# A change to a kernel

A Trainium2 kernel in raw Bass. Each change is traced through the code before it is run; then its result is given, and at the end why.

## The inputs

From the reference program:

~~~python
kernel_name = 'mk_pixart_seq_d1_seqx_r2_222b25'
~~~

The reference program's inputs, by name, type and shape:

~~~text
x: float32 [16, 256, 512]
cond_1024: float32 [16, 512]
ctx_1024: float32 [16, 256, 512]
L0_xcond_ln1_w: float32 [1024, 512]
L0_xcond_ln1_b: float32 [1024]
L0_xcond_ln2_w: float32 [1024, 512]
L0_xcond_ln2_b: float32 [1024]
L0_xcond_ln3_w: float32 [1024, 512]
L0_xcond_ln3_b: float32 [1024]
L0_xcond_qkv_w: float32 [1536, 512]
L0_xcond_sa_out_w: float32 [512, 512]
L0_xcond_q_w: float32 [512, 512]
L0_xcond_k_w: float32 [512, 512]
L0_xcond_v_w: float32 [512, 512]
L0_xcond_ca_out_w: float32 [512, 512]
L0_xcond_ffn_w1: float32 [2048, 512]
L0_xcond_ffn_b1: float32 [2048]
L0_xcond_ffn_w2: float32 [512, 2048]
L0_xcond_ffn_b2: float32 [512]
~~~

## The kernel

This version passes the check below. Parts that the changes do not touch are left out, as marked.

~~~python
from contextlib import ExitStack
import concourse.bass as bass
import numpy as np
from concourse import mybir
F32 = mybir.dt.float32
F32R = mybir.dt.float32r
ACT = mybir.ActivationFunctionType
ALU = mybir.AluOpType
AX = mybir.AxisListType
P = 128
EPS = 1e-5
ROPE_BASE = 10000.0
class Queue:
    def __init__(self, sem):
        self.sem, self.count, self.items = sem, 0, []
    def put(self, make, *tickets, signal=True):
        self.items.append((tickets, make, self.sem if signal else None, 1))
        self.count += 1 if signal else 0
        return (self.sem, self.count) if signal else None
    def dma(self, make, slot, *tickets):
        slot.count += 16
        self.items.append((tickets, make, slot.sem, 16))
        return (slot.sem, slot.count)
    def wait(self, *tickets):
        self.items.append((tickets, None, None, 0))
    def play(self, eng):
        reached = {}
        for tickets, make, sem, step in self.items:
            for ticket in tickets:
                if ticket is not None and reached.get(id(ticket[0]), 0) < ticket[1]:
                    eng.wait_ge(ticket[0], ticket[1])
                    reached[id(ticket[0])] = ticket[1]
            if make is not None:
                ins = make(eng)
                if sem is not None:
                    ins.then_inc(sem, step)
class Slot:
    def __init__(self, sem):
        self.sem, self.count = sem, 0
class Pace:
    def __init__(self):
        self.now, self.waiting = 0.0, []
    def later(self, delay, step):
        self.waiting.append((self.now + delay, len(self.waiting), step))
        self.waiting.sort(key=lambda w: w[0])
    def spend(self, us):
        end = self.now + us
        while self.waiting and self.waiting[0][0] <= end:
            due, _, step = self.waiting.pop(0)
            self.now = max(self.now, due)
            step()
        self.now = end
    def flush(self):
        while self.waiting:
            self.spend(max(0.0, self.waiting[0][0] - self.now))
def block_kernel(nc, x, condT, ctxT, lnT, lnb, attnT, w1T, b1, w2T, b2, cos, sin, pick, ident_in, x1, x2, out):
    B, L, D = x.shape
    HALF = cos.shape[1]
    HD = 2 * HALF
    H = D // HD
    F = b1.shape[1] * P
    KC = D // P
    T = L // P
    HG = H // 2
    FC = F // P
    SCALE = float(HD) ** -0.5
    ROWS = 3 * HD
    MROWS = ROWS + 2 * HG
    VW = HD + 1
    OH = 4
    N_ITEMS = 2 * B
    with ExitStack() as whole:
        def sem(name):
            return whole.enter_context(nc.semaphore(name))
        def keep(name, shape, dt=F32):
            return whole.enter_context(nc.sbuf_tensor(name, shape, dt))
        ident = keep("ident", [P, P])
        gb = keep("gb", [P, 3, 2 * KC, B])
        neg_half = keep("neg_half", [P, 4])
        w_hi, w_lo = (keep(f"w_{part}", [P, 4 * KC, D], F32R) for part in ("hi", "lo"))
        pe, act, dve, pool, sp = (Queue(sem(n)) for n in ("pe_done", "act_done", "dve_done", "pool_done", "sp_done"))
        slots = {}
        pace = Pace()
        def slot(name):
            if name not in slots:
                slots[name] = Slot(sem(name))
            return slots[name]
        def run(queues):
            with nc.Block() as block:
                @block.tensor
                def _(eng):
                    pe.play(eng)
                @block.scalar
                def _(eng):
                    act.play(eng)
                @block.vector
                def _(eng):
                    dve.play(eng)
                @block.gpsimd
                def _(eng):
                    pool.play(eng)
                @block.sync
                def _(eng):
                    sp.play(eng)
# ... lines 105 to 107 left out
        EARLY = 3 * KC
        def hidden_row(k):
            c = k // 2
            if k % 2 == 0:
                return (w1T[:, c * P:(c + 1) * P].rearrange("(k p) f -> p k f", p=P),
                        lambda raw: raw.rearrange("p (k f) -> p k f", k=KC))
            return w2T[c * P:(c + 1) * P, :], lambda raw: raw
        with ExitStack() as stage:
            def sb(name, shape, dt=F32):
                return stage.enter_context(nc.sbuf_tensor(name, shape, dt))
            MATS = ("q", "k", "v", "o")
            NW = 4
            w_raw = sb("w_raw", [P, NW, D])
            ln_b = sb("ln_b", [P, 3, 2 * KC])
            cond_sb = sb("cond_sb", [P, KC, B])
# ... lines 123 to 137 left out
            rope_s = sb("rope_s", [P, D])
            rot_hi, rot_lo = ({m: sb(f"{m}_{part}", [P, KC, L], F32R) for m in "qk"} for part in ("hi", "lo"))
            CH = P // HD
            NG = 3
            qT = sb("qT", [MROWS, NG, HG, L], F32R)
            kT = sb("kT", [MROWS, NG, HG, L], F32R)
            NV = 3
            v_sb = [sb(f"v_sb{i}", [P, T, H, VW]) for i in range(NV)]
            neg_max = [sb(f"neg_max{i}", [P, T, HG]) for i in range(2)]
            max_parts = sb("max_parts", [P, T, 2, HG])
            maxT = sb("maxT", [2 * HG, L], F32R)
            NP = 3
            prob = sb("prob", [P, NP, T, L])
            rden = sb("rden", [P, OH, T])
            o_sb = sb("o_sb", [P, T, D])
            o_hi = sb("o_hi", [P, KC, L], F32R)
            o_lo = sb("o_lo", [P, KC, L], F32R)
            def psum(name, n):
                return stage.enter_context(nc.psum_tensor(name, [P, n, 512], F32))
            ps_s = psum("ps_s", 2)
            ps_t = psum("ps_t", 2)
            ps_o = psum("ps_o", 1)
            NB = 3
            ps_g = psum("ps_g", NB)
            GEMM = 3 * KC * 0.216
            SETTLE = 0.6
            loaded_small = {
                "cond": sp.dma(lambda e: e.dma_start(cond_sb[:, :, :], condT.rearrange("(c p) b -> p c b", p=P)), slot("cond_in")),
                "lnb": sp.dma(lambda e: e.dma_start(ln_b[:, :, :], lnb), slot("lnb_in")),
                "ident": sp.dma(lambda e: e.dma_start(ident[:, :], ident_in), slot("ident_in")),
                "pick": sp.dma(lambda e: e.dma_start(pick_sb[ROWS:MROWS, :], pick), slot("pick_in")),
                "cos": sp.dma(lambda e: e.dma_start(cos_sb[:, :, :], cos.rearrange("(t p) d -> p t d", p=P)), slot("cos_in")),
                "sin": sp.dma(lambda e: e.dma_start(sin_sb[:, :, :, :], sin.rearrange("(t p) s d -> p t s d", p=P)), slot("sin_in")),
            }
            last = {}
            free_banks = [(n, None) for n in range(NB)]
            def take_bank():
                return free_banks.pop(0)
            def give_bank(n, reader):
                free_banks.append((n, reader))
            x_loaded, res_loaded, stored = {}, {}, {}
            def load_x(i):
                layer, b = divmod(i, B)
                src = x if layer == 0 else x1
                x_loaded[i] = sp.dma(lambda e: e.dma_start(xn[:, :, :], src[b].rearrange("(t p) d -> p t d", p=P)),
                                     slot("x_in"), last.get("xn_read"), stored.get((layer - 1, b)))
            def load_res(i):
                layer, b = divmod(i, B)
                src = x if layer == 0 else x1
                res_loaded[i] = sp.dma(lambda e: e.dma_start(res[:, :, :], src[b].rearrange("(t p) d -> p t d", p=P)),
                                       slot("res_in"), stored.get(divmod(i - 1, B)), stored.get((layer - 1, b)))
            gb_ready = {}
            def modulation(n):
                s = {}
                def chunk(c):
                    if c == 0:
                        s["bank"] = take_bank()
                    bank, free = s["bank"]
                    r = 2 * (c % (NW // 2))
                    got = sp.dma(lambda e: e.dma_start(w_raw[:, r:r + 2, :].rearrange("p a d -> p (a d)"), lnT[n, c * P:(c + 1) * P, :]),
                                 slot(f"w_raw_in{r}"), *raw_free[r:r + 2])
                    for m in range(2 * KC):
                        row = w_raw[:, r + m // KC, (m % KC) * P:(m % KC + 1) * P]
                        done = pe.put(lambda e, m=m, row=row: e.matmul(
                            ps_g[:, bank, m * B:(m + 1) * B], row, cond_sb[:, c, :], start=c == 0 and m == 0,
                            stop=c == KC - 1, skip_group_check=True),
                            got, loaded_small["cond"], free, signal=m == 2 * KC - 1)
                    raw_free[r:r + 2] = [done, done]
                    if c == KC - 1:
                        added = dve.put(lambda e: e.tensor_tensor(
                            gb[:, n, :, :], ps_g[:, bank, 0:2 * KC * B].rearrange("p (m b) -> p m b", b=B),
                            ln_b[:, n, :].unsqueeze(2).broadcast_to([P, 2 * KC, B]), ALU.add), done, loaded_small["lnb"])
                        give_bank(bank, added)
                        gb_ready[n] = dve.put(lambda e: e.tensor_scalar(
                            gb[:, n, 0:KC, :], gb[:, n, 0:KC, :], 1.0, None, ALU.add), added)
                for c in range(KC):
                    yield 1.0, lambda c=c: chunk(c)
            raw_free = [None] * NW
            raw_turn = [0]
            row_free = [None] * (4 * KC)
            row_ready = {}
            def load_row(name, row, src, view):
                r = raw_turn[0] % NW
                raw_turn[0] += 1
                got = sp.dma(lambda e: e.dma_start(view(w_raw[:, r, :]), src), slot(f"w_raw_in{r}"), raw_free[r])
                def split():
                    hi = act.put(lambda e: e.activation(w_hi[:, row, :], w_raw[:, r, :], ACT.Copy), got, row_free[row])
                    lo = dve.put(lambda e: e.tensor_tensor(
                        w_lo[:, row, :], w_raw[:, r, :], w_hi[:, row, :].bitcast(F32), ALU.subtract), hi)
                    raw_free[r] = lo
                    row_ready[name] = lo
                return split
            rows_to_load = []
            loading = [0]
            def load_rows():
                while rows_to_load and loading[0] < NW:
                    split = load_row(*rows_to_load.pop(0))
                    loading[0] += 1
                    def finish(split=split):
                        split()
                        loading[0] -= 1
                        load_rows()
                    pace.later(2.5, finish)
            def load_weight(layer, m):
                n = MATS.index(m)
                rows_to_load.extend(((layer, m, c), n * KC + c, attnT[layer, n, c * P:(c + 1) * P, :], lambda raw: raw)
                                    for c in range(KC))
                load_rows()
            ones = [dve.put(lambda e, i=i: e.memset(v_sb[i][:, :, :, HD:VW], 1.0)) for i in range(NV)]
            dve.put(lambda e: e.memset(neg_half[:, :], -0.5))
            group_ready = {}
            weighed_last = {}
            v_ready, v_done = {}, {}
            x_ready, ctx_ready = {}, {}
            stacked = {}
            rot_free = {"q": (), "k": ()}
            stacking = []
            rope_turn = [0]
            rope_free = [None, None]
            def norm(i):
                for t in range(T):
                    seen = dve.put(lambda e, t=t: e.bn_stats(stats[:, t, :], xn[:, t, :]), x_loaded[i])
                for t in range(T):
                    agg = dve.put(lambda e, t=t: e.bn_aggr(mv[:, t, :], stats[:, t, :]), seen)
                shifted = dve.put(lambda e: e.tensor_scalar(rstd_in[:, :], mv[:, :, 1], EPS, None, ALU.add), agg)
                root = pool.put(lambda e: e.tensor_tensor(rstd[:, :], rstd_in[:, :], neg_half[:, 0:T], ALU.pow), shifted)
                def scale():
                    for t in range(T):
                        last["xn"] = dve.put(lambda e, t=t: e.tensor_scalar(
                            xn[:, t, :], xn[:, t, :], mv[:, t, 0:1], rstd[:, t:t + 1], ALU.subtract, ALU.mult), root)
                pace.later(2.5, scale)
            def turn_x(i, half):
                layer, b = divmod(i, B)
                n, free = take_bank()
                for c in range(2):
                    for t in range(T):
                        k = 2 * half + c
                        done = pe.put(lambda e, c=c, t=t, k=k: e.transpose(
                            ps_g[:, n, c * L + t * P:c * L + (t + 1) * P], xn[:, t, k * P:(k + 1) * P], ident[:, :]),
                            last["xn"], loaded_small["ident"], free)
                last["xn_read"] = done
                if half == 1 and i + 1 < N_ITEMS:
                    load_x(i + 1)
                for c in range(2):
                    k = 2 * half + c
                    full = act.put(lambda e, c=c, k=k: e.activation(
                        xT[:, k, :], ps_g[:, n, c * L:(c + 1) * L], ACT.Identity,
                        bias=gb[:, layer, KC + k, b:b + 1], scale=gb[:, layer, k, b:b + 1]),
                        done, gb_ready[layer], last.get("xT"))
                give_bank(n, full)
                ks = slice(2 * half, 2 * half + 2)
                hi = act.put(lambda e: e.activation(x_hi[:, ks, :], xT[:, ks, :], ACT.Copy), full, last.get("x_split"))
                def low():
                    done = dve.put(lambda e: e.tensor_tensor(
                        x_lo[:, ks, :], xT[:, ks, :], x_hi[:, ks, :].bitcast(F32), ALU.subtract), hi)
                    x_ready[i, half] = done
                    if layer == 0:
                        ctx_ready[i, half] = done
                    if half == 1:
                        last["xT"] = done
                pace.later(1.5, low)
            def split_ctx(i):
                b = i % B
                full = sp.dma(lambda e: e.dma_start(xT[:, :, :], ctxT[b].rearrange("(c p) l -> p c l", p=P)), slot("ctx_in"),
                              last["xT"])
                pieces = [slice(2 * half, 2 * half + 2) for half in range(2)]
                def split():
                    his = [act.put(lambda e, ks=ks: e.activation(ctx_hi[:, ks, :], xT[:, ks, :], ACT.Copy), full, last.get("ctx_split"))
                           for ks in pieces]
                    def low():
                        for half, (ks, hi) in enumerate(zip(pieces, his)):
                            ctx_ready[i, half] = dve.put(lambda e, ks=ks: e.tensor_tensor(
                                ctx_lo[:, ks, :], xT[:, ks, :], ctx_hi[:, ks, :].bitcast(F32), ALU.subtract), hi)
                        last["xT"] = ctx_ready[i, 1]
                    pace.later(1.0, low)
                pace.later(2.5, split)
            def project(layer, m, t, hi, lo, ready, after):
                row = MATS.index(m) * KC
                s = {}
                def chunk(c):
                    if c == 0:
                        s["bank"] = take_bank()
                    n, free = s["bank"]
                    for j, (a, w) in enumerate(((hi, w_hi), (hi, w_lo), (lo, w_hi))):
                        done = pe.put(lambda e, a=a, w=w, j=j: e.matmul(
                            ps_g[:, n, :], a[:, c, t * P:(t + 1) * P], w[:, row + c, :],
                            start=c == 0 and j == 0, stop=c == KC - 1 and j == 2),
                            ready(c // 2), row_ready[layer, m, c], free, signal=j == 2)
                    row_free[row + c] = done
                    if c == KC - 1:
                        after(n, done)
                for c in range(KC):
                    yield GEMM / KC, lambda c=c: chunk(c), lambda c=c: (layer, m, c) in row_ready
            def rope_and_turn(i, m, t, n, done):
                r = rope_turn[0] % 2
                rope_turn[0] += 1
                turned_out = rope_c[r]
                free_out = rope_free[r]
                assert free_out != "taken"
                rope_free[r] = "taken"
                dve.put(lambda e: e.tensor_tensor(
                    turned_out[:, :].rearrange("p (h d) -> p h d", d=HALF), ps_g[:, n, :].rearrange("p (h d) -> p h d", d=HALF),
                    cos_sb[:, t, :].unsqueeze(1).broadcast_to([P, 2 * H, HALF]), ALU.mult),
                    done, free_out, loaded_small["cos"])
                rotated = dve.put(lambda e: e.tensor_tensor(
                    rope_s[:, :].rearrange("p (h s d) -> p h s d", s=2, d=HALF),
                    ps_g[:, n, :].rearrange("p (h s d) -> p h s d", s=2, d=HALF)[:, :, ::-1, :],
                    sin_sb[:, t, :, :].unsqueeze(1).broadcast_to([P, H, 2, HALF]), ALU.mult),
                    last.get("rope_s"), loaded_small["sin"])
                give_bank(n, rotated)
                total = pool.put(lambda e: e.tensor_tensor(turned_out[:, :], turned_out[:, :], rope_s[:, :], ALU.add), rotated)
                last["rope_s"] = total
                def turn():
                    if i and stacked.get((i - 1, m), 0) < 2:
                        pace.later(0.5, turn)
                        return
                    b, free = take_bank()
                    for c in range(KC):
                        done = pe.put(lambda e, c=c: e.transpose(
                            ps_g[:, b, c * P:(c + 1) * P], turned_out[:, c * P:(c + 1) * P], ident[:, :]),
                            total, free, signal=c == KC - 1)
                    rope_free[r] = done
                    got = ps_g[:, b, :].rearrange("p (c l) -> p c l", l=P)
                    mine = slice(t * P, (t + 1) * P)
                    hi = act.put(lambda e: e.activation(rot_hi[m][:, :, mine], got, ACT.Copy), done, *rot_free[m])
                    lo = dve.put(lambda e: e.tensor_tensor(
                        rot_lo[m][:, :, mine], got, rot_hi[m][:, :, mine].bitcast(F32), ALU.subtract), hi, *rot_free[m])
                    give_bank(b, lo)
                    if t == T - 1:
                        for g in range(2):
                            stack_set(2 * i + g, m, lo)
                pace.later(2.8, turn)
            def stack_set(G, m, ready):
                dst = qT if m == "q" else kT
                parts = (rot_hi, rot_hi, rot_lo) if m == "q" else (rot_hi, rot_lo, rot_hi)
                chunks = slice((G % 2) * HG // CH, (G % 2 + 1) * HG // CH)
                left = [3 * CH]
                def start(j, s):
                    copied = sp.dma(lambda e: e.dma_start(
                        dst[s * HD:(s + 1) * HD, G % NG, j::CH, :].bitcast(F32),
                        parts[s][m][j * HD:(j + 1) * HD, chunks, :].bitcast(F32)),
                        slot(f"stack_{m}{G % 2}"), ready, weighed_last.get(before(G, j)))
                    left[0] -= 1
                    if not left[0]:
                        group_ready.setdefault(G, []).append(copied)
                        rot_free[m] = (*rot_free[m], copied) if G % 2 else (copied,)
                        stacked[G // 2, m] = stacked.get((G // 2, m), 0) + 1
                for j in range(CH):
                    for s in range(3):
                        stacking.append((G, j, lambda j=j, s=s: start(j, s)))
            def before(G, j):
                return (G - NG) * HG + j + HG - CH
            def stack_some(n):
                stacking.sort(key=lambda entry: entry[:2])
                while n and stacking and (stacking[0][0] < NG or before(*stacking[0][:2]) in weighed_last):
                    stacking.pop(0)[2]()
                    n -= 1
            def qk(i, m, t):
                layer = i // B
                if m == "k" and layer:
                    hi, lo, ready = ctx_hi, ctx_lo, lambda half: ctx_ready[i, half]
                else:
                    hi, lo, ready = x_hi, x_lo, lambda half: x_ready[i, half]
                def after(n, done):
                    rope_and_turn(i, m, t, n, done)
                return project(layer, m, t, hi, lo, ready, after)
            def v(i, t):
                layer = i // B
                hi, lo = (ctx_hi, ctx_lo) if layer else (x_hi, x_lo)
                def after(n, done):
                    v_ready[i] = act.put(lambda e: e.activation(
                        v_sb[i % NV][:, t, :, 0:HD], ps_g[:, n, :].rearrange("p (h d) -> p h d", d=HD), ACT.Copy),
                        done, v_done[i - NV] if i >= NV else None)
                    give_bank(n, v_ready[i])
                    last["x_split"] = last["ctx_split"] = done
                return project(layer, "v", t, hi, lo, lambda half: ctx_ready[i, half], after)
            score_reader = [None, None]
            probT_reader = [None, None]
            prob_reader = [None] * NP
            out_reader = [None]
            max_ready = {}
            o_ready, maxes_read, mixed = {}, {}, {}
            def scores(G, j):
                n = j % 2
                ring = G % NG
                for t in range(T):
                    done = pe.put(lambda e, t=t: e.matmul(
                        ps_s[:, n, t * L:(t + 1) * L], qT[0:ROWS, ring, j, t * P:(t + 1) * P], kT[0:ROWS, ring, j, :],
                        start=True, stop=True), *group_ready[G], score_reader[n], signal=t == T - 1)
                score_reader[n] = dve.put(lambda e: e.tensor_reduce(
                    neg_max[G % 2][:, :, j], ps_s[:, n, :].rearrange("p (t l) -> p t l", l=L), AX.X, ALU.max, negate=True),
                    done, maxes_read.get(G - 2))
                if j == HG - 1:
                    found = score_reader[n]
                    parts = max_parts
                    def halve():
                        hi = dve.put(lambda e: e.tensor_copy(parts[:, :, 0, :].bitcast(F32R), neg_max[G % 2][:, :, :]),
                                     found, last.get("max_parts"))
                        maxes_read[G] = dve.put(lambda e: e.tensor_tensor(
                            parts[:, :, 1, :], neg_max[G % 2][:, :, :], parts[:, :, 0, :], ALU.subtract), hi)
                    pace.later(0.0, halve)
                    pace.later(2.6, lambda: spread_max(G))
            def spread_max(G):
                n, free = take_bank()
                for t in range(T):
                    done = pe.put(lambda e, t=t: e.transpose(
                        ps_g[0:2 * HG, n, t * P:(t + 1) * P], max_parts[:, t, :, :].rearrange("p s h -> p (s h)"), ident[:, :]),
                        maxes_read[G], free, signal=t == T - 1)
                last["max_parts"] = done
                copied = act.put(lambda e: e.activation(maxT[:, :], ps_g[0:2 * HG, n, 0:L], ACT.Copy), done, last.get("maxT"))
                give_bank(n, copied)
                last["maxT"] = max_ready[G] = act.dma(lambda e: e.dma_start(
                    qT[ROWS:MROWS, G % NG, :, :].bitcast(F32),
                    maxT[:, :].bitcast(F32).unsqueeze(1).broadcast_to([2 * HG, HG, L])), slot("max_in"), copied)
            def weigh(G, j):
                n, p = j % 2, (G * HG + j) % NP
                ring = G % NG
                for t in range(T):
                    done = pe.put(lambda e, t=t: e.matmul(
                        ps_t[:, n, t * L:(t + 1) * L], kT[:, ring, j, t * P:(t + 1) * P], qT[:, ring, j, :],
                        start=True, stop=True), max_ready[G], *ones, probT_reader[n], signal=t == T - 1)
                weighed_last[G * HG + j] = done
                probT_reader[n] = act.put(lambda e: e.activation(
                    prob[:, p, :, :].rearrange("p t l -> p (t l)"), ps_t[:, n, :], ACT.Exp, scale=SCALE),
                    done, prob_reader[p])
                return probT_reader[n]
            def mix(G, j, weighed):
                i, g = divmod(G, 2)
                h = g * HG + j
                p = (G * HG + j) % NP
                o = j % OH
                base = o * T * VW
                for t in range(T):
                    for k in range(T):
                        done = pe.put(lambda e, t=t, k=k: e.matmul(
                            ps_o[:, 0, base + t * VW:base + (t + 1) * VW], prob[:, p, k, t * P:(t + 1) * P],
                            v_sb[i % NV][:, k, h, :], start=k == 0, stop=k == T - 1),
                            weighed, v_ready[i], *ones, out_reader[0] if o == 0 else None, signal=(t, k) == (T - 1, T - 1))
                prob_reader[p] = done
                mixed[i] = h + 1
                if h == H - 1:
                    v_done[i] = done
                if o == OH - 1:
                    got = ps_o[:, 0, 0:OH * T * VW].rearrange("p (h t w) -> p h t w", t=T, w=VW)
                    inv = dve.put(lambda e: e.reciprocal(rden[:, :, :], got[:, :, :, HD]), done, out_reader[0])
                    for t in range(T):
                        o_ready[i] = dve.put(lambda e, t=t: e.tensor_tensor(
                            o_sb[:, t, (h - OH + 1) * HD:(h + 1) * HD].rearrange("p (h d) -> p h d", d=HD),
                            got[:, :, t, 0:HD], rden[:, :, t].unsqueeze(2).broadcast_to([P, OH, HD]), ALU.mult),
                            inv, last.get("o_read"))
                    out_reader[0] = o_ready[i]
            o_split_ready = {}
            def turn_o(i, half):
                assert mixed[i] == H
                n, free = take_bank()
                for c in range(2):
                    k = 2 * half + c
                    for t in range(T):
                        done = pe.put(lambda e, c=c, t=t, k=k: e.transpose(
                            ps_g[:, n, c * L + t * P:c * L + (t + 1) * P], o_sb[:, t, k * P:(k + 1) * P], ident[:, :]),
                            o_ready[i], free, signal=(c, t) == (1, T - 1))
                last["o_read"] = done
                ks = slice(2 * half, 2 * half + 2)
                got = ps_g[:, n, :].rearrange("p (c l) -> p c l", l=L)
                hi = act.put(lambda e: e.activation(o_hi[:, ks, :], got, ACT.Copy), done, last.get("o_split"))
                o_split_ready[i, half] = dve.put(lambda e: e.tensor_tensor(
                    o_lo[:, ks, :], got, o_hi[:, ks, :].bitcast(F32), ALU.subtract), hi)
                give_bank(n, o_split_ready[i, half])
            def out_proj(i, t):
                layer, b = divmod(i, B)
                def after(n, done):
                    added = dve.put(lambda e: e.tensor_tensor(res[:, t, :], ps_g[:, n, :], res[:, t, :], ALU.add),
                                    done, res_loaded[i])
                    give_bank(n, added)
                    last["o_split"] = done
                    if t == T - 1:
                        dst = x1 if layer == 0 else x2
                        stored[layer, b] = sp.dma(lambda e: e.dma_start(
                            dst[b].rearrange("(t p) d -> p t d", p=P), res[:, :, :]), slot("x_out"), added)
                return project(layer, "o", t, o_hi, o_lo, lambda half: o_split_ready[i, half], after)
            def first_step(i):
                if i + 2 < N_ITEMS:
                    yield 0.0, lambda: norm(i + 2)
                if i + 1 < N_ITEMS:
                    yield from v(i + 1, 0)
                    for m in "kq":
                        for t in range(T):
                            yield from qk(i + 1, m, t)
                if i == B - 2:
                    yield 0.0, lambda: (load_weight(1, "k"), load_weight(1, "q"))
            def second_step(i):
                if i + 1 < N_ITEMS:
                    yield from v(i + 1, 1)
                if i == B - 2:
                    yield 0.0, lambda: load_weight(1, "v")
                if i == N_ITEMS - 2:
                    yield 0.0, first_hidden_rows
                if i >= 1:
                    yield 0.0, lambda: load_res(i - 1)
                if i + 2 < N_ITEMS:
                    yield 0.43, lambda: turn_x(i + 2, 0)
                if i >= 1:
                    yield 0.43, lambda: turn_o(i - 1, 0), lambda: mixed[i - 1] == H and mixed.get(i, 0) >= 1
                if i + 2 < N_ITEMS:
                    yield 0.43, lambda: turn_x(i + 2, 1)
                if i >= 1:
                    yield 0.43, lambda: turn_o(i - 1, 1)
                if i + 2 < N_ITEMS and i + 2 >= B:
                    yield 0.0, lambda: split_ctx(i + 2), lambda: (i + 2, 1) in x_ready
                if i >= 1:
                    for t in range(T):
                        yield from out_proj(i - 1, t)
                if i == B:
                    yield 0.0, lambda: load_weight(1, "o")
                if i < 2:
                    yield from modulation(i + 1)
            def first_hidden_rows():
                for k in range(EARLY):
                    rows_to_load.append((("ffn", k), k, *hidden_row(k)))
                load_rows()
            def drive(steps):
                for cost, step, *ready in steps:
                    while ready and not ready[0]():
                        pace.spend(0.2)
                    step()
                    pace.spend(cost)
            load_x(0)
            norm(0)
            for _, step in modulation(0):
                step()
            for m in ("k", "q", "v", "o"):
                load_weight(0, m)
            for r in range(NG):
                ones.append(dve.put(lambda e, r=r: e.tensor_copy(
                    kT[ROWS:MROWS, r, :, :], pick_sb[ROWS:MROWS, :].unsqueeze(2).broadcast_to([2 * HG, HG, L])),
                    loaded_small["pick"]))
            pace.spend(3.0)
            for half in range(2):
                turn_x(0, half)
            pace.spend(2.5)
            norm(1)
            for m in "kq":
                for t in range(T):
                    drive(qk(0, m, t))
            for t in range(T):
                drive(v(0, t))
            for half in range(2):
                turn_x(1, half)
            pace.spend(4.0)
            stack_some(2 * 2 * 3 * CH)
            LAG = 3
            N_HEADS_ALL = N_ITEMS * H
            weighed = {}
            def head(n):
                return divmod(n, HG)
            def fill_some(fill, state, goal):
                while fill and state[0] + fill[0][0] / 2 <= goal and (len(fill[0]) < 3 or fill[0][2]()):
                    cost, step = fill.pop(0)[:2]
                    step()
                    pace.spend(cost)
                    state[0] += cost
            for G in range(2 * N_ITEMS):
                i, g = divmod(G, 2)
                fill = list(second_step(i) if g else first_step(i))
                total = sum(f[0] for f in fill)
                state = [0.0]
                for j in range(HG):
                    n = G * HG + j
                    if j == 0:
                        assert len(group_ready[G]) == 2
                    scores(G, j)
                    pace.spend(0.21)
                    stack_some(2)
                    fill_some(fill, state, total * (3 * j + 1) / (3 * HG))
# ... lines 612 to 640 left out
        with ExitStack() as stage:
            def sb(name, shape, dt=F32):
                return stage.enter_context(nc.sbuf_tensor(name, shape, dt))
            U = 4 * P
            UT = U // P
            NU = B * L // U
            more_hi, more_lo = (sb(f"f_w_{part}", [P, 2 * FC - 4 * KC, D], F32R) for part in ("hi", "lo"))
# ... lines 648 to 650 left out
            NR = 4
# ... lines 652 to 664 left out
            NH = 2
# ... lines 666 to 668 left out
            ps_y = stage.enter_context(nc.psum_tensor("ps_y", [P, UT, 512], F32))
            ps_h = stage.enter_context(nc.psum_tensor("ps_h", [P, 2, 512], F32))
            ps_x = stage.enter_context(nc.psum_tensor("ps_x", [P, 2, 512], F32))
# ... lines 672 to 675 left out
            x_loaded, res_loaded = {}, {}
            def load(u, dst, name, *free):
                per = U // L
                return [sp.dma(lambda e, j=j: e.dma_start(
                    dst[:, j * T:(j + 1) * T, :], x2[u * per + j].rearrange("(t p) d -> p t d", p=P)),
                    slot(f"{name}{j}"), *free) for j in range(per)]
# ... lines 682 to 685 left out
            def load_row(k):
                r = k % NR
                src, view = hidden_row(k)
                raw_loaded[k] = sp.dma(lambda e: e.dma_start(view(raw[r][:, :]), src), slot(f"f_raw_in{r}"), f_raw_free[r])
            def split_row(k):
                r = k % NR
                w_h, w_l = place[list(place)[k]]
                hi = act.put(lambda e: e.activation(w_h, raw[r][:, :], ACT.Copy), raw_loaded[k])
                w_ready[list(place)[k]] = f_raw_free[r] = dve.put(
                    lambda e: e.tensor_tensor(w_l, raw[r][:, :], w_h.bitcast(F32), ALU.subtract), hi)
                if k + NR < len(place):
                    load_row(k + NR)
# ... lines 698 to 701 left out
            def norm_unit(u):
                for t in range(UT):
                    dve.put(lambda e, t=t: e.bn_stats(stats[:, t, :], xn[:, t, :]), *x_loaded[u])
                s = (dve.sem, dve.count)
                for t in range(UT):
                    a = dve.put(lambda e, t=t: e.bn_aggr(mv[:, t, :], stats[:, t, :]), s)
                shifted = dve.put(lambda e: e.tensor_scalar(rstd_in[:, :], mv[:, :, 1], EPS, None, ALU.add), a)
                root = pool.put(lambda e: e.tensor_tensor(rstd[:, :], rstd_in[:, :], half_sb[:, :], ALU.pow), shifted, half_set)
                for t in range(UT):
                    state["xn"] = dve.put(lambda e, t=t: e.tensor_scalar(
                        xn[:, t, :], xn[:, t, :], mv[:, t, 0:1], rstd[:, t:t + 1], ALU.subtract, ALU.mult), root)
            def residual(u):
                loaded = load(u, res, "f_res_in", *state["sent"])
                for t in range(UT):
                    res_ready[u] = pool.put(lambda e, t=t: e.tensor_tensor(res[:, t, :], res[:, t, :], b2_sb[:, :], ALU.add),
                                            *loaded, sp_b[1])
# ... lines 718 to 761 left out
            def down(u, c):
# ... lines 763 to 774 left out
                if c == FC - 1:
# ... lines 776 to 781 left out
                    else:
                        sp.wait(*state["sent"])
            norm_unit(0)
            residual(0)
# ... lines 786 to 789 left out
            LAG = 1
# ... lines 791 to 809 left out
def rope_tables(length, half):
    inv_freq = (1.0 / np.float32(ROPE_BASE) ** (np.arange(half, dtype=np.float32) / np.float32(half))).astype(np.float32)
    ang = np.arange(length, dtype=np.float32)[:, None] * inv_freq[None, :]
    cos = np.cos(ang).astype(np.float32)
    sin = np.sin(ang).astype(np.float32)
    return cos, np.ascontiguousarray(np.stack([-sin, sin], 1))
def kernel(x, cond_1024, ctx_1024, L0_xcond_ln1_w, L0_xcond_ln1_b, L0_xcond_ln2_w, L0_xcond_ln2_b,
# ... lines 817 to 821 left out
    B, L, D = a["x"].shape
    half = 16
    cos, sin = rope_tables(L, half)
    ln_w = [a[f"L0_xcond_ln{n}_w"].T for n in (1, 2, 3)]
    ln_b = [a[f"L0_xcond_ln{n}_b"].reshape(-1, P).T for n in (1, 2, 3)]
# ... lines 827 to 829 left out
    arrays = {
# ... lines 831 to 842 left out
        "pick": np.tile(np.eye(D // (2 * half) // 2, dtype=np.float32), (2, 1)),
# ... lines 844 to 847 left out
    ins = [nc.dram_tensor(f"in_{n}", v.shape, mybir.dt.from_np(v.dtype), kind="ExternalInput").ap() for n, v in arrays.items()]
    x1, x2 = (nc.dram_tensor(n, (B, L, D), F32, kind="Internal").ap() for n in ("x_after_self", "x_after_cross"))
    out = nc.dram_tensor("out_y", (B, L, D), F32, kind="ExternalOutput").ap()
# ... lines 851 to 854 left out
~~~

## The check

Each version is built for the chip and then run in the instruction-level simulator with its race detector on. The run must end, and the outputs must be finite and agree with the reference within bounds. A version can fail by a data race, a semaphore race, a deadlock, NaN or inf, wrong values, a read of memory that it has not written, or a refusal by the build. The simulator fills memory that was never written with NaN and refuses most reads of bytes that still belong to an earlier tile.

## Change 1, to the kernel above

~~~diff
--- before.py
+++ after.py
@@ -156,8 +156,7 @@
                 return stage.enter_context(nc.psum_tensor(name, [P, n, 512], F32))
             ps_s = psum("ps_s", 2)
             ps_t = psum("ps_t", 2)
-            ps_o = psum("ps_o", 1)
-            NB = 3
+            NB = 4
             ps_g = psum("ps_g", NB)
             GEMM = 3 * KC * 0.216
             SETTLE = 0.6
@@ -186,32 +185,6 @@
                 src = x if layer == 0 else x1
                 res_loaded[i] = sp.dma(lambda e: e.dma_start(res[:, :, :], src[b].rearrange("(t p) d -> p t d", p=P)),
                                        slot("res_in"), stored.get(divmod(i - 1, B)), stored.get((layer - 1, b)))
-            gb_ready = {}
-            def modulation(n):
-                s = {}
-                def chunk(c):
-                    if c == 0:
-                        s["bank"] = take_bank()
-                    bank, free = s["bank"]
-                    r = 2 * (c % (NW // 2))
-                    got = sp.dma(lambda e: e.dma_start(w_raw[:, r:r + 2, :].rearrange("p a d -> p (a d)"), lnT[n, c * P:(c + 1) * P, :]),
-                                 slot(f"w_raw_in{r}"), *raw_free[r:r + 2])
-                    for m in range(2 * KC):
-                        row = w_raw[:, r + m // KC, (m % KC) * P:(m % KC + 1) * P]
-                        done = pe.put(lambda e, m=m, row=row: e.matmul(
-                            ps_g[:, bank, m * B:(m + 1) * B], row, cond_sb[:, c, :], start=c == 0 and m == 0,
-                            stop=c == KC - 1, skip_group_check=True),
-                            got, loaded_small["cond"], free, signal=m == 2 * KC - 1)
-                    raw_free[r:r + 2] = [done, done]
-                    if c == KC - 1:
-                        added = dve.put(lambda e: e.tensor_tensor(
-                            gb[:, n, :, :], ps_g[:, bank, 0:2 * KC * B].rearrange("p (m b) -> p m b", b=B),
-                            ln_b[:, n, :].unsqueeze(2).broadcast_to([P, 2 * KC, B]), ALU.add), done, loaded_small["lnb"])
-                        give_bank(bank, added)
-                        gb_ready[n] = dve.put(lambda e: e.tensor_scalar(
-                            gb[:, n, 0:KC, :], gb[:, n, 0:KC, :], 1.0, None, ALU.add), added)
-                for c in range(KC):
-                    yield 1.0, lambda c=c: chunk(c)
             raw_free = [None] * NW
             raw_turn = [0]
             row_free = [None] * (4 * KC)
@@ -243,6 +216,40 @@
                 rows_to_load.extend(((layer, m, c), n * KC + c, attnT[layer, n, c * P:(c + 1) * P, :], lambda raw: raw)
                                     for c in range(KC))
                 load_rows()
+            gb_ready = {}
+            def modulation(n):
+                s = {}
+                def load(c):
+                    r = 2 * (c % (NW // 2))
+                    s["got", c] = sp.dma(lambda e: e.dma_start(
+                        w_raw[:, r:r + 2, :].rearrange("p a d -> p (a d)"), lnT[n, c * P:(c + 1) * P, :]),
+                        slot(f"w_raw_in{r}"), *raw_free[r:r + 2])
+                def start():
+                    assert not loading[0]
+                    for c in range(NW // 2):
+                        load(c)
+                def chunk(c):
+                    if c == 0:
+                        s["bank"] = take_bank()
+                    bank, free = s["bank"]
+                    r = 2 * (c % (NW // 2))
+                    for m in range(2 * KC):
+                        row = w_raw[:, r + m // KC, (m % KC) * P:(m % KC + 1) * P]
+                        done = pe.put(lambda e, m=m, row=row: e.matmul(
+                            ps_g[:, bank, m * B:(m + 1) * B], row, cond_sb[:, c, :], start=c == 0 and m == 0,
+                            stop=c == KC - 1, skip_group_check=True),
+                            s["got", c], loaded_small["cond"], free, signal=m == 2 * KC - 1)
+                    raw_free[r:r + 2] = [done, done]
+                    if c + NW // 2 < KC:
+                        load(c + NW // 2)
+                    if c == KC - 1:
+                        added = dve.put(lambda e: e.tensor_tensor(
+                            gb[:, n, :, :], ps_g[:, bank, 0:2 * KC * B].rearrange("p (m b) -> p m b", b=B),
+                            ln_b[:, n, :].unsqueeze(2).broadcast_to([P, 2 * KC, B]), ALU.add), done, loaded_small["lnb"])
+                        give_bank(bank, added)
+                        gb_ready[n] = dve.put(lambda e: e.tensor_scalar(
+                            gb[:, n, 0:KC, :], gb[:, n, 0:KC, :], 1.0, None, ALU.add), added)
+                return start, [(1.0, lambda c=c: chunk(c)) for c in range(KC)]
             ones = [dve.put(lambda e, i=i: e.memset(v_sb[i][:, :, :, HD:VW], 1.0)) for i in range(NV)]
             dve.put(lambda e: e.memset(neg_half[:, :], -0.5))
             group_ready = {}
@@ -310,8 +317,8 @@
                                 ctx_lo[:, ks, :], xT[:, ks, :], ctx_hi[:, ks, :].bitcast(F32), ALU.subtract), hi)
                         last["xT"] = ctx_ready[i, 1]
                     pace.later(1.0, low)
-                pace.later(2.5, split)
-            def project(layer, m, t, hi, lo, ready, after):
+                pace.later(6.0, split)
+            def project(layer, m, t, hi, lo, ready, after, known=lambda: True):
                 row = MATS.index(m) * KC
                 s = {}
                 def chunk(c):
@@ -327,7 +334,7 @@
                     if c == KC - 1:
                         after(n, done)
                 for c in range(KC):
-                    yield GEMM / KC, lambda c=c: chunk(c), lambda c=c: (layer, m, c) in row_ready
+                    yield GEMM / KC, lambda c=c: chunk(c), lambda c=c: (layer, m, c) in row_ready and known()
             def rope_and_turn(i, m, t, n, done):
                 r = rope_turn[0] % 2
                 rope_turn[0] += 1
@@ -366,7 +373,7 @@
                     if t == T - 1:
                         for g in range(2):
                             stack_set(2 * i + g, m, lo)
-                pace.later(2.8, turn)
+                pace.later(3.4, turn)
             def stack_set(G, m, ready):
                 dst = qT if m == "q" else kT
                 parts = (rot_hi, rot_hi, rot_lo) if m == "q" else (rot_hi, rot_lo, rot_hi)
@@ -410,11 +417,11 @@
                         done, v_done[i - NV] if i >= NV else None)
                     give_bank(n, v_ready[i])
                     last["x_split"] = last["ctx_split"] = done
-                return project(layer, "v", t, hi, lo, lambda half: ctx_ready[i, half], after)
+                return project(layer, "v", t, hi, lo, lambda half: ctx_ready[i, half], after, lambda: (i, 1) in ctx_ready)
             score_reader = [None, None]
             probT_reader = [None, None]
             prob_reader = [None] * NP
-            out_reader = [None]
+            out_bank = [None]
             max_ready = {}
             o_ready, maxes_read, mixed = {}, {}, {}
             def scores(G, j):
@@ -467,25 +474,29 @@
                 p = (G * HG + j) % NP
                 o = j % OH
                 base = o * T * VW
+                if o == 0:
+                    out_bank[0] = take_bank()
+                n, free = out_bank[0]
                 for t in range(T):
                     for k in range(T):
                         done = pe.put(lambda e, t=t, k=k: e.matmul(
-                            ps_o[:, 0, base + t * VW:base + (t + 1) * VW], prob[:, p, k, t * P:(t + 1) * P],
+                            ps_g[:, n, base + t * VW:base + (t + 1) * VW], prob[:, p, k, t * P:(t + 1) * P],
                             v_sb[i % NV][:, k, h, :], start=k == 0, stop=k == T - 1),
-                            weighed, v_ready[i], *ones, out_reader[0] if o == 0 else None, signal=(t, k) == (T - 1, T - 1))
+                            weighed, v_ready[i], *ones, free, signal=(t, k) == (T - 1, T - 1))
                 prob_reader[p] = done
                 mixed[i] = h + 1
                 if h == H - 1:
                     v_done[i] = done
                 if o == OH - 1:
-                    got = ps_o[:, 0, 0:OH * T * VW].rearrange("p (h t w) -> p h t w", t=T, w=VW)
-                    inv = dve.put(lambda e: e.reciprocal(rden[:, :, :], got[:, :, :, HD]), done, out_reader[0])
+                    got = ps_g[:, n, 0:OH * T * VW].rearrange("p (h t w) -> p h t w", t=T, w=VW)
+                    inv = dve.put(lambda e: e.reciprocal(rden[:, :, :], got[:, :, :, HD]), done, last.get("rden_read"))
                     for t in range(T):
                         o_ready[i] = dve.put(lambda e, t=t: e.tensor_tensor(
                             o_sb[:, t, (h - OH + 1) * HD:(h + 1) * HD].rearrange("p (h d) -> p h d", d=HD),
                             got[:, :, t, 0:HD], rden[:, :, t].unsqueeze(2).broadcast_to([P, OH, HD]), ALU.mult),
                             inv, last.get("o_read"))
-                    out_reader[0] = o_ready[i]
+                    last["rden_read"] = o_ready[i]
+                    give_bank(n, o_ready[i])
             o_split_ready = {}
             def turn_o(i, half):
                 assert mixed[i] == H
@@ -526,6 +537,9 @@
                 if i == B - 2:
                     yield 0.0, lambda: (load_weight(1, "k"), load_weight(1, "q"))
             def second_step(i):
+                if i < 2:
+                    start, products = modulation(i + 1)
+                    yield 0.0, start
                 if i + 1 < N_ITEMS:
                     yield from v(i + 1, 1)
                 if i == B - 2:
@@ -534,14 +548,14 @@
                     yield 0.0, first_hidden_rows
                 if i >= 1:
                     yield 0.0, lambda: load_res(i - 1)
+                if i >= 1:
+                    yield 0.43, lambda: turn_o(i - 1, 0), lambda: mixed[i - 1] == H and mixed.get(i, 0) >= 1
                 if i + 2 < N_ITEMS:
                     yield 0.43, lambda: turn_x(i + 2, 0)
                 if i >= 1:
-                    yield 0.43, lambda: turn_o(i - 1, 0), lambda: mixed[i - 1] == H and mixed.get(i, 0) >= 1
+                    yield 0.43, lambda: turn_o(i - 1, 1)
                 if i + 2 < N_ITEMS:
                     yield 0.43, lambda: turn_x(i + 2, 1)
-                if i >= 1:
-                    yield 0.43, lambda: turn_o(i - 1, 1)
                 if i + 2 < N_ITEMS and i + 2 >= B:
                     yield 0.0, lambda: split_ctx(i + 2), lambda: (i + 2, 1) in x_ready
                 if i >= 1:
@@ -550,7 +564,7 @@
                 if i == B:
                     yield 0.0, lambda: load_weight(1, "o")
                 if i < 2:
-                    yield from modulation(i + 1)
+                    yield from products
             def first_hidden_rows():
                 for k in range(EARLY):
                     rows_to_load.append((("ffn", k), k, *hidden_row(k)))
@@ -561,9 +575,12 @@
                         pace.spend(0.2)
                     step()
                     pace.spend(cost)
+                    stack_some(1)
             load_x(0)
             norm(0)
-            for _, step in modulation(0):
+            start, products = modulation(0)
+            start()
+            for _, step in products:
                 step()
             for m in ("k", "q", "v", "o"):
                 load_weight(0, m)
@@ -584,7 +601,8 @@
             for half in range(2):
                 turn_x(1, half)
             pace.spend(4.0)
-            stack_some(2 * 2 * 3 * CH)
+            while stacking and stacking[0][0] == 0:
+                stack_some(1)
             LAG = 3
             N_HEADS_ALL = N_ITEMS * H
             weighed = {}
~~~

### Trace

1. The hunks in order.
 - `ps_o` goes and `NB` becomes 4, so `ps_g` has four banks.
 - `modulation` moves below `load_weight`. It returns `start` and a list of products, and its DMAs into `w_raw` (slots `w_raw_in0`, `w_raw_in2`) are issued ahead.
 - The `split_ctx` delay goes from 2.5 to 6.0, and `project` gets `known`.
 - The `turn` delay goes from 2.8 to 3.4.
 - `v` passes `known` over `ctx_ready`.
 - `out_reader` becomes `out_bank`, and `mix` takes its bank from the pool. `rden` is guarded by `last["rden_read"]`.
 - `second_step` calls `modulation` first and puts each `turn_o` before its `turn_x`.
 - `drive` calls `stack_some(1)`, and the prologue stacks only group 0.

2. Shapes. `ps_s[:, n, t * L...]` with 512 columns fits T=2, L=256. The rope chunks give HD=32, D=512, KC=4, H=16, HG=8, CH=4. `turn_x(i+2)` at `i = B-2` needs `gb_ready[1]`, which excludes B=2. stands for B>2; `NU = B*L//512` suggests an even B, and the inputs give B=16.

3. PSUM space. Before, 2+2+1+3 = 8 banks; after, 2+2+4 = 8. The Trainium skill's page on PSUM gives 8 banks, so the total fits.

4. Can `free_banks.pop(0)` meet an empty list? Holders that span calls are `mix` (four heads), one `project` and one `modulation`. Projects and modulation products are fill steps run in sequence, so only one of them holds a bank at a time. `turn`, `turn_x`, `turn_o` and `spread_max` take and give inside one call. The maximum is three of four.

5. `mix` in the pool. At o=0 it does `out_bank[0] = take_bank()`. Heads o=1..3 reuse the same `n, free`, and no one else can pop that bank before `give_bank(n, o_ready[i])` at o=3. Each matmul carries `free`, the last reader of the bank's previous tenant: ACT for `v`, `turn_x` and `spread_max`; DVE for rope, `turn`, `turn_o`, `out_proj`, `modulation` and `mix` itself. Where both engines read (`turn`, `turn_o`), the DVE ticket waited on `hi`. PE is therefore ordered behind both readers.

6. Accumulation bits. The PSUM page says `first_mm` clears bits over the whole bank in the written quadrants, not data. Each output region runs k=0 then k=1 back to back, so no second group opens between them. Other tenants' starts go to other banks. Columns 0..263 (4*2*33) are all written before `got` reads them.

7. `rden`. The reciprocal overwrites what the previous multiplications read. `last.get("rden_read")` is the previous `o_ready`, on DVE, whose count covers both t. The first trip gets None with nothing to protect. The removed `out_reader` also guarded the bank, and `free` replaces that.

8. `modulation` loads. `start()` issues c=0 into rows 0-1 (slot in0) and c=1 into rows 2-3 (slot in2), behind `*raw_free[r:r + 2]`. Chunk 0 multiplies after `s["got", 0]`, sets `raw_free[0:2]` to its last matmul, then `load(2)` waits on that. Chunk 1 does the same with `load(3)`. At c=2,3, `c + 2 < 4` is false. Two DMAs on one slot are never in flight together, so no increment can satisfy the wrong wait.

9. Can `load_row` take a `w_raw` row between `start()` and the products? For n=0 the weights are queued after the products. For n=1,2 the calls sit in `second_step(0)` and `second_step(1)`, while `load_weight(1, ...)` begins at i=B-2=14. Is `assert not loading[0]` safe? The 16 layer-0 rows go four at a time per 2.5 us, about 10 us. The prologue spends over 25 us before group 0, and group 0 adds more. It holds. `second_step` is listed eagerly, yet `start` and the chunks still run when popped, and `products` is bound under the same `i < 2`.

10. `split_ctx` at +6.0, low at +7.0. Three readers could outrun it.
 - `v(i+2, 0)` is gated by `(i, 1) in ctx_ready`, and the k projection follows it in the same step list, so its lookup finds the keys.
 - ACT overwriting `ctx_hi` waits on `ctx_split`, the last matmul of `v(i+1, 1)`, which was issued earlier in the step; the next `v` is gated.
 - The next `turn_x` rewriting `xT` comes after a whole `first_step`, whose k and v chunks cannot pass until `ctx_ready` exists. `last["xT"]` is set in that same callback, so the guard is current.

11. Order of `turn_o` and `turn_x`. `weigh(G)` needs `max_ready[G]`, known only after all eight heads of G are scored, so mixing of G cannot start before group G+1. `o_sb` must be read by `turn_o(i-1, 0)` before head 3 of item i writes it. The gate `mixed.get(i, 0) >= 1` stays on the first `turn_o`, and the second now precedes `turn_x(i+2, 1)`, so it is earlier than before. Apart from `free`, the tickets of `turn_x` do not depend on `turn_o`.

12. Stacking. The 12 k entries of each of G=0,1 appear about 8 us into the drives, the q ones about 13 us in. `drive` pops roughly 12 of G=0, and the `while` empties the rest; both turns have fired by then, since the v drives and `spend(4.0)` exceed 3.4. Group 0 thus starts with 24 entries of G=1 pending. `assert len(group_ready[G]) == 2` at G=1 needs them gone within eight heads. The printed `stack_some(2)` gives 16. The rest of the loop body is left out; the old steady state of 48 entries per 16 heads already needs three per head, so more pops must be there.

13. Does this backlog trip `assert free_out != "taken"`? Item 1's k turn waits for `stacked[0, "k"] == 2`, about 21 pops. The q projection of t=0 ends near 80% of the fill, about head 6.4. At four per head the turn opens near head 5.3; at exactly three it opens near head 7 and would trip. The lines that decide it are left out, so this remains a residual risk. The 3.4 delay itself is under the 5.2 us between reuses of one `rope_c`.

14. Slot `stack_m1` is shared by G and G+2. Could early pops let G+2's increments meet G's wait? For odd G+2, `before` names a head of group G-1 with j≥4. It is weighed on PE in group G or G+1, after `scores(G, 0)` passed its wait. For even G+2, `ready` comes from PE transposes issued after `scores(G, 0)`. Both cases are ordered. `rot_free` is still complete, because `turn` checks `stacked` before it reads the tickets.

15. Cycles. Every ticket names an item already put in a queue, so waits only point backwards and cannot close a loop.

16. Weighing up. No race, stale read or cycle was found. The riskiest new access is the `mix` write into a pooled bank, closed by `free` on each matmul together with `give_bank(n, o_ready[i])`. The open point is the stacking rate in the lines left out. The forecast is that the version passes.

Verdict before the run: it passes the check (chance of passing: 86 in 100).

### Result

The version passed the check.

## Why change 1 passed

A near version failed with a data race:

~~~text
PsumBankConflict: PSUM bank conflict (core 0): PE WRITE(ps_o) and the earlier DVE READ(ps_o) both use PSUM bank 4, partitions 0-31, and nothing orders them: the earlier instruction is DVE instruction #95 and engine PE is only synchronized with DVE instructions through #89.
Prior Instruction I-12769 : DVE TensorTensor out=[dt.float32@o_sb_set+512:[[1024, 128], [1, 64]]] in=[dt.float32@ps_o_set+33:[[512, 128], [66, 2], [1, 32]], dt.float32@rden_set+1:[[4, 128], [2, 2], [0, 32]]] op=AluOpType.mult  update:S[dve_done]++1
[cut]
~~~

From that version to this one:

~~~diff
--- before.py
+++ after.py
@@ -68,6 +68,5 @@
     MROWS = ROWS + 2 * HG
     VW = HD + 1
-    OH = 2
-    NO = 3
+    OH = 4
     N_ITEMS = 2 * B
     with ExitStack() as whole:
@@ -158,6 +157,5 @@
             ps_s = psum("ps_s", 2)
             ps_t = psum("ps_t", 2)
-            ps_o = psum("ps_o", 1)
-            NB = 3
+            NB = 4
             ps_g = psum("ps_g", NB)
             GEMM = 3 * KC * 0.216
@@ -424,5 +422,5 @@
             probT_reader = [None, None]
             prob_reader = [None] * NP
-            out_reader = [None] * NO
+            out_bank = [None]
             max_ready = {}
             o_ready, maxes_read, mixed = {}, {}, {}
@@ -476,13 +474,14 @@
                 p = (G * HG + j) % NP
                 o = j % OH
-                place = (G * HG + j) // OH % NO
-                first = place * OH * T * VW
-                base = first + o * T * VW
+                base = o * T * VW
+                if o == 0:
+                    out_bank[0] = take_bank()
+                n, free = out_bank[0]
                 for t in range(T):
                     for k in range(T):
                         done = pe.put(lambda e, t=t, k=k: e.matmul(
-                            ps_o[:, 0, base + t * VW:base + (t + 1) * VW], prob[:, p, k, t * P:(t + 1) * P],
+                            ps_g[:, n, base + t * VW:base + (t + 1) * VW], prob[:, p, k, t * P:(t + 1) * P],
                             v_sb[i % NV][:, k, h, :], start=k == 0, stop=k == T - 1),
-                            weighed, v_ready[i], *ones, out_reader[place] if o == 0 else None, signal=(t, k) == (T - 1, T - 1))
+                            weighed, v_ready[i], *ones, free, signal=(t, k) == (T - 1, T - 1))
                 prob_reader[p] = done
                 mixed[i] = h + 1
@@ -490,6 +489,6 @@
                     v_done[i] = done
                 if o == OH - 1:
-                    got = ps_o[:, 0, first:first + OH * T * VW].rearrange("p (h t w) -> p h t w", t=T, w=VW)
-                    inv = dve.put(lambda e: e.reciprocal(rden[:, :, :], got[:, :, :, HD]), done, out_reader[(place - 1) % NO])
+                    got = ps_g[:, n, 0:OH * T * VW].rearrange("p (h t w) -> p h t w", t=T, w=VW)
+                    inv = dve.put(lambda e: e.reciprocal(rden[:, :, :], got[:, :, :, HD]), done, last.get("rden_read"))
                     for t in range(T):
                         o_ready[i] = dve.put(lambda e, t=t: e.tensor_tensor(
@@ -497,5 +496,6 @@
                             got[:, :, t, 0:HD], rden[:, :, t].unsqueeze(2).broadcast_to([P, OH, HD]), ALU.mult),
                             inv, last.get("o_read"))
-                    out_reader[place] = o_ready[i]
+                    last["rden_read"] = o_ready[i]
+                    give_bank(n, o_ready[i])
             o_split_ready = {}
             def turn_o(i, half):
~~~

The place most easily broken is the attention output in `mix`. PE writes four heads into one bank, and DVE then reads it for the reciprocal and the multiplications.

Two lines keep this right. `if o == 0: out_bank[0] = take_bank()` gives each set of four heads a bank, and every matmul waits on that bank's `free`. `give_bank(n, o_ready[i])` returns the bank only with the last DVE read as its ticket. The next set can go to another bank, and any later tenant waits for that read.

The near version had one bank, `ps_o`, split into `NO = 3` places of 2*2*33 = 132 columns each. Of the DVE reads of that bank, the matmuls of a place's first head named only `out_reader[place]`, the reader of their own columns, and that is `None` on a place's first use.

The message names a DVE multiplication reading `ps_o_set+33`, which is place 0 with t=1, as DVE #95. PE was synchronized only through #89. The PE write is not named in the printed part; likely it went to place 1.

The rule comes from the message and from the Trainium skill's page on PSUM: guard by bank and quadrant, because disjoint columns of one bank still collide.

On a chip. No chip run of this version is shown, and a pass in the simulator leaves that open.

The trace in hindsight. The forecast was right. Step 5 decided it: the bank has one owner from `take_bank` to `give_bank`, and `free` covers its last readers. Steps 4 and 7 support it with at most three of four banks held and the `rden` guard.

Steps 12 and 13 rested partly on left-out loop lines. "more pops must be there" is an inference from 48 entries per 16 heads against the printed two per head. Steps 11 and 14 also lean on an unprinted order of `weigh` and `mix`.

The result settles that neither `assert len(group_ready[G]) == 2` nor `assert free_out != "taken"` trips. It does not show the popping rate.

To carry over. When PSUM outputs are regrouped or moved into a shared pool, check that the first PE write to a bank waits for the last read of any columns in that bank, not just of the columns it overwrites.
